# A change to a kernel

A Trainium2 kernel in raw Bass. Each change is traced through the code before it is run; then its result is given, and at the end why.

## The inputs

The reference program's inputs, by name, type and shape:

~~~text
x: float32 [6250, 128]
src: int32 [106250]
dst: int32 [106250]
edge_attr_16: float32 [106250, 16]
edge_attr_3: float32 [106250, 3]
edge_weight: float32 [106250]
edge_weight1: float32 [106250, 1]
L0_gnn_Wq: float32 [128, 128]
L0_gnn_bq: float32 [128]
L0_gnn_Wk: float32 [128, 128]
L0_gnn_bk: float32 [128]
L0_gnn_Wv: float32 [128, 128]
L0_gnn_bv: float32 [128]
L0_gnn_We1: float32 [128, 1]
L0_gnn_be1: float32 [128]
L0_gnn_We2: float32 [8, 128]
L0_gnn_be2: float32 [8]
L0_gnn_Wo: float32 [128, 128]
L0_gnn_bo: float32 [128]
L0_gnn_ln_g: float32 [128]
L0_gnn_ln_b: float32 [128]
L1_gnn_W_l: float32 [128, 128]
L1_gnn_b_l: float32 [128]
L1_gnn_W_r: float32 [128, 128]
L1_gnn_b_r: float32 [128]
L1_gnn_att: float32 [4, 32]
L1_gnn_bias: float32 [128]
L2_gnn_W: float32 [128, 128]
L2_gnn_att_src: float32 [128]
L2_gnn_att_dst: float32 [128]
L2_gnn_bias: float32 [128]
L2_gnn_gamma: float32 [128]
L2_gnn_beta: float32 [128]
L3_gnn_Wr0: float32 [128, 128]
L3_gnn_br0: float32 [128]
L3_gnn_Ws0: float32 [128, 128]
L3_gnn_Wr1: float32 [128, 128]
L3_gnn_br1: float32 [128]
L3_gnn_Ws1: float32 [128, 128]
~~~

## The kernel

This version passes the check below. Parts that the changes do not touch are left out, as marked.

~~~python
from contextlib import ExitStack, contextmanager
import concourse.bass as bass
from concourse import mybir
P = 128
N = 6250
E = 106250
D = 128
NB = 50
NP = NB * P
G = 7
R = 126
W = G * P
T = R * G
EP = T * P
SLOTS = 3
CB = 5
NC = NB // CB
assert EP >= E + N and NP >= N + P and R % SLOTS == 0 and R % 2 == 0 and NC * CB == NB and NC % 2 == 0
H0, H1 = 8, 4
HB = 50
# ... lines 21 to 30 left out
class Stage:
# ... lines 32 to 39 left out
    def ps(self, name, shape, dt=F32):
        return self.stack.enter_context(self.nc.psum_tensor(f"{self.name}_ps_{name}", shape, dt))
# ... lines 42 to 44 left out
        st = Stage(nc, name, stack)
# ... lines 46 to 55 left out
def pipelined(eng, rounds, slots, prepare, finish):
    def steps(i, more):
        for s in range(slots):
            if s + 1 < slots:
                prepare(i, s + 1)
            elif more:
                prepare(i + 1, 0)
            finish(i, s)
    prepare(0, 0)
    with eng.Fori(0, rounds - 1) as i:
        steps(i, True)
    steps(rounds - 1, False)
# ... lines 68 to 72 left out
def group(col, gi, width=1):
    return col[:, bass.ds(gi * (G * width), G * width)]
class Order:
    def __init__(self, nc, name, keep):
# ... lines 77 to 79 left out
        self.rel_rows = nc.dram_tensor(f"rel_rows_{name}", [R, 8, P], BF16).ap()
# ... lines 81 to 85 left out
        self.weight = sb("weight", [P, T])
# ... lines 87 to 90 left out
def constants(nc, keep, orders):
# ... lines 92 to 95 left out
    c.ident, c.ident_bf = sb("ident", [P, P]), sb("ident_bf", [P, P], BF16)
    c.lane, c.column = sb("lane", [P, 1]), sb("column", [P, P])
    c.before, c.after = sb("before", [P, P]), sb("after", [P, P])
    c.ones = sb("ones", [P, P])
    c.minus_pick = sb("minus_pick", [8, G, P], BF16)
    with stage(nc, "constants") as st:
        pick = st.sb("pick", [8, G, P])
        made, ones_ready, ident_ready, pick_ready, bf_ready = (
            st.sem(n) for n in ("made", "ones", "ident", "pick_ready", "bf"))
        with nc.Block() as block:
            @block.gpsimd
            def _(pool):
                pool.memset(c.ident[:], 0.0).then_inc(ident_ready, 1)
                pool.wait_ge(ident_ready, 1)
                pool.affine_select(out=c.ident[:], in_=c.ident[:], compare_op=ALU.not_equal, fill=1.0, base=0,
# ... lines 111 to 131 left out
            def _(dve):
                dve.wait_ge(ident_ready, 2)
                dve.wait_ge(made, 4)
                dve.tensor_copy(c.ident_bf[:], c.ident[:]).then_inc(bf_ready, 1)
# ... lines 136 to 141 left out
def sort_edges(nc, c, o, key_d, other_d, weight_d, real_d, counts, counted_before, count_next=None):
    with stage(nc, f"load_{o.name}") as st:
        key, other = st.sb("key", [P, T], I32), st.sb("other", [P, T], I32)
        weight, real = st.sb("weight", [P, T]), st.sb("real", [P, T])
# ... lines 146 to 155 left out
        ps_counts, ps_sums = st.ps("counts", [P, 512]), st.ps("sums", [P, 512])
# ... lines 157 to 159 left out
        with nc.Block() as block:
            @block.sync
            def _(sp):
                for buf, src in ((key, key_d), (other, other_d), (weight, weight_d), (real, real_d)):
# ... lines 164 to 166 left out
            def _(act):
                act.wait_ge(loaded, 64)
                for f, buf in enumerate((key, other, weight, real)):
                    act.copy(pay[:, :, f], buf[:]).then_inc(paid, 1)
                act.wait_ge(paid, 4)
                if not counted_before:
                    act.wait_ge(counted, 1)
                    act.copy(counts[:], ps_counts[:, 0:HB]).then_inc(copied, 1)
                    act.wait_ge(copied, 1)
            @block.vector
            def _(dve):
# ... lines 178 to 192 left out
                if not counted_before:
                    dve.sem_inc(hot_used, 2)
                    with dve.Fori(0, R // 2) as i:
# ... lines 196 to 209 left out
            def _(pe):
                pe.wait_ge(cleared, 1)
                pe.matmul(ps_counts[:, 0:HB], zero[:], zero[:, 0:HB], start=True, stop=True, skip_group_check=True)
                if not counted_before:
                    with pe.Fori(0, R // 2) as i:
                        for s in range(2):
                            gi = 2 * i + s
                            pe.wait_ge(hot_ready, 2 * gi + 2)
                            for j in range(G):
                                mm = pe.matmul(ps_counts[:, 0:HB], one_lo[:, s, :, j], one_hi[:, s, :, j],
                                               start=False, stop=True, skip_group_check=True)
                            mm.then_inc(hot_used, 1)
# ... lines 222 to 231 left out
        ps_lo, ps_key = st.ps("lo", [P, 8, P]), st.ps("key", [P, 8, P])
        ps_run, ps_look = st.ps("run", [P, 512]), st.ps("look", [P, G, 64])
# ... lines 234 to 242 left out
        with nc.Block() as block:
            @block.tensor
            def _(pe):
                def spread_keys(i, s):
                    gi = 2 * i + s
                    pe.wait_ge(keys_read, gi + 1)
                    for j in range(G):
                        col = bass.ds(gi * G + j, 1)
# ... lines 251 to 254 left out
                        mm = pe.matmul(ps_key[:, j, :], b, c.ident_bf[:], start=False, stop=True)
                    mm.then_inc(spread, 1)
# ... lines 257 to 275 left out
                pe.matmul(ps_run[:, 0:HB], c.ident[:], first[:], start=True, stop=True,
                          skip_group_check=True).then_inc(ran, 1)
                pipelined(pe, R // 2, 2, spread_keys, look_up)
            @block.scalar
            def _(act):
                with act.Fori(0, R // 2) as i:
                    for s in range(2):
                        gi = 2 * i + s
                        act.wait_ge(slot_free, gi + 1)
                        act.copy(pay_slot[:, s].rearrange("p g f -> p (g f)"),
                                 group(pay[:].rearrange("p t f -> p (t f)"), gi, 4)).then_inc(staged, 1)
                        for j in range(G):
                            k = (s * G + j) % 2
                            act.wait_ge(ran, gi * G + (j + 1))
                            act.copy(running[:, k, :], ps_run[:, 0:HB]).then_inc(snapped, 1)
            @block.vector
            def _(dve):
                def compare(i, s):
# ... lines 294 to 306 left out
                    for j in range(G):
                        dve.scalar_tensor_tensor(same[:, j, :], ps_key[:, j, :], pay[:, bass.ds(gi * G + j, 1), 0],
# ... lines 309 to 325 left out
                pipelined(dve, R // 2, 2, compare, place)
# ... lines 327 to 330 left out
            def _(pool):
                with pool.Fori(0, R // 2) as i:
                    for s in range(2):
# ... lines 334 to 337 left out
                        for j in range(G):
                            pool.indirect_dma_start(
                                o.payload, bass.IndirectOffsetOnAxis(ap=at_i[:, s, j:j + 1].bitcast(U32), axis=0),
                                pay_slot[:, s, j, :], None).then_inc(scattered[s], 16)
            @block.sync
            def _(sp):
                sp.sem_inc(slot_free, 2)
                with sp.Fori(0, R // 2) as i:
# ... lines 346 to 348 left out
    with stage(nc, f"rows_{o.name}") as st:
# ... lines 350 to 355 left out
        loaded, steps, based, based2, turned = (st.sem(n) for n in ("loaded", "steps", "based", "based2", "turned"))
        edge_keys = o.payload.rearrange("(r w) f -> r w f", w=W)
        ps_flag = st.ps("flag", [P, 2, P])
        with nc.Block() as block:
# ... lines 360 to 377 left out
            def _(dve):
# ... lines 379 to 388 left out
                link(dve.tensor_tensor(rel[:].rearrange("r (g e) -> r g e", e=P),
                                       key[:].rearrange("r (g e) -> r g e", e=P), over_tiles(firsts, P), ALU.subtract))
                link(dve.tensor_copy(rel_ones[:, 0:G, :], rel[:].rearrange("r (g e) -> r g e", e=P)))
                link(dve.tensor_tensor(o.start[:, 1:W], key[:, 1:W], key[:, 0:W - 1], ALU.not_equal))
                link(dve.tensor_tensor(o.start[:, 0:1], key[:, 0:1], last_key[0:R, :], ALU.not_equal))
                link(dve.tensor_tensor(o.end[:, 0:W - 1], key[:, 1:W], key[:, 0:W - 1], ALU.not_equal))
                link(dve.tensor_tensor(o.end[:, W - 1:W], key[:, W - 1:W], next_key[0:R, :], ALU.not_equal))
                link(dve.tensor_reduce(flag[:, 0:1], o.start[:], AX.X, ALU.max))
                link(dve.tensor_reduce(flag[:, 1:2], o.end[:], AX.X, ALU.max))
                dve.wait_ge(turned, 1)
                link(dve.tensor_copy(o.has_start[:], ps_flag[0:1, 0, 0:R]))
                link(dve.tensor_copy(o.has_end[:], ps_flag[0:1, 1, 0:R]))
            @block.tensor
            def _(pe):
                pe.wait_ge(steps, 14)
                pe.transpose(ps_flag[0:1, 0, 0:R], flag[:, 0:1], c.ident[0:R, 0:R])
                pe.transpose(ps_flag[0:1, 1, 0:R], flag[:, 1:2], c.ident[0:R, 0:R]).then_inc(turned, 1)
        rows_to_columns(nc, c, f"turn_{o.name}", [
            (rows[:, :, 1], [o.other[:, 0:T]]), (rel[:], [o.rel[:], o.rel_bf[:]]), (rows[:, :, 2], [o.weight[:]])])
        if o.real is not None:
            with stage(nc, f"real_{o.name}") as st2:
                done = st2.sem("done")
                with nc.Block() as block:
                    @block.vector
                    def _(dve):
                        dve.tensor_copy(o.real[:], rows[:, :, 3]).then_inc(done, 1)
                        dve.tensor_copy(o.length[:], rows[:, :, 2]).then_inc(done, 1)
                        dve.wait_ge(done, 2)
def rows_to_columns(nc, c, name, pairs):
    with stage(nc, name) as st:
        ps = st.ps("turn", [P, 2, 8, P])
        turned, copied = st.sem("turned"), st.sem("copied")
        with nc.Block() as block:
            @block.tensor
            def _(pe):
                done = 0
                for n, (row, cols) in enumerate(pairs):
                    if n >= 2:
                        pe.wait_ge(copied, sum(len(x) for _, x in pairs[:n - 1]))
                    for g in range(G):
                        mm = pe.transpose(ps[:, n % 2, g, 0:R], row[:, g * P:(g + 1) * P], c.ident[0:R, 0:R])
                    mm.then_inc(turned, 1)
            @block.scalar
            def _(act):
                for n, (row, cols) in enumerate(pairs):
                    act.wait_ge(turned, n + 1)
                    for col in cols:
                        act.copy(col.rearrange("p (r g) -> p g r", g=G),
                                 ps[:, n % 2, 0:G, 0:R]).then_inc(copied, 1)
                act.wait_ge(copied, sum(len(x) for _, x in pairs))
def load_weights(nc, name, loads):
    with stage(nc, name) as st:
        loaded = st.sem("loaded")
        with nc.Block() as block:
            @block.sync
            def _(sp):
                with nc.allow_non_contiguous_dma(reason="vectors across partitions, once"):
                    for dst, src in loads:
                        sp.dma_start(dst, src).then_inc(loaded, 16)
                sp.wait_ge(loaded, 16 * len(loads))
def spread_row(vec, n):
    return vec.rearrange("(o n) -> o n", o=1).to_broadcast([P, n])
def transpose_weights(nc, c, name, pairs):
    with stage(nc, name) as st:
        ps = st.ps("turn", [P, len(pairs), 512])
        turned, copied = st.sem("turned"), st.sem("copied")
        with nc.Block() as block:
            @block.tensor
            def _(pe):
                for n, (dst, src) in enumerate(pairs):
                    k, m = src.shape
                    pe.transpose(ps[0:m, n, 0:k], src, c.ident[0:k, 0:k]).then_inc(turned, 1)
            @block.vector
            def _(dve):
                for n, (dst, src) in enumerate(pairs):
                    k, m = src.shape
                    dve.wait_ge(turned, n + 1)
                    dve.tensor_copy(dst, ps[0:m, n, 0:k]).then_inc(copied, 1)
                dve.wait_ge(copied, len(pairs))
def node_tables(nc, c, name, x, weight, bias, out_w, tables, dots=None):
# ... lines 469 to 475 stand in the diff
        n_st = len(tables) + (dots is not None)
# ... lines 477 to 504 stand in the diff
                with dve.Fori(0, NC // 2) as i:
                    for s in range(2):
                        n = 2 * i + s
                        dve.wait_ge(multiplied, n + 3)
                        dve.wait_ge(slot_free, n + 1)
                        if bias is None:
                            dve.tensor_copy(y[:, s], ps_y[:, :, 0:out_w]).then_inc(y_ready, 1)
                        else:
                            dve.tensor_tensor(y[:, s], ps_y[:, :, 0:out_w], per_tile(bias, CB), ALU.add).then_inc(y_ready, 1)
                        if dots is not None:
                            dve.wait_ge(y_ready, n + 2)
                            dve.tensor_tensor(prod[:], y[:, s, :, 0:D], per_tile(dots[0], CB),
                                              ALU.mult).then_inc(dot_ready, 1)
                            dve.wait_ge(dot_ready, 2 * n + 1)
                            dve.tensor_reduce(dot[:, s], prod[:], AX.X, ALU.add).then_inc(dot_ready, 1)
            @block.sync
            def _(sp):
                sp.sem_inc(slot_free, 2)
                with sp.Fori(0, NC // 2) as i:
                    for s in range(2):
                        n = 2 * i + s
                        sp.wait_ge(y_ready, n + 2)
                        if dots is not None:
                            sp.wait_ge(dot_ready, 2 * n + 2)
                        for table, c0, w in tables:
                            sp.dma_start(table[bass.ds(n * (CB * P), CB * P), :].rearrange("(q p) d -> p q d", p=P),
                                         y[:, s, :, c0:c0 + w]).then_inc(stored[s], 16)
                        if dots is not None:
                            with nc.allow_non_contiguous_dma(reason="one value per node"):
                                sp.dma_start(dots[1][bass.ds(n * (CB * P), CB * P), :].rearrange("(q p) o -> p (q o)", p=P),
                                             dot[:, s]).then_inc(stored[s], 16)
                    for s in range(2):
                        sp.wait_ge(stored[s], (16 * n_st) * (i + 1))
                        sp.sem_inc(slot_free, 1)
def edge_scores(nc, c, o, name, table, table_w, window, window_w, spill, spill_at, scores, heads, mode, k):
    with stage(nc, name) as st:
        idx = st.sb("idx", [P, SLOTS, G], I32)
        rel = st.sb("rel", [P, SLOTS, G], BF16)
        rows = st.sb("rows", [P, SLOTS, G, table_w])
        win = st.sb("win", [P, SLOTS, G, window_w])
        hot_t = st.sb("hot_t", [P, SLOTS, G, P])
        prod, act_m = st.sb("prod", [P, G, D]), st.sb("act_m", [P, G, D])
        red = st.sb("red", [P, G * heads])
        ps_rel, ps_x = st.ps("rel", [P, 8, P]), st.ps("x", [P, 8, P])
        (idx_staged, rel_staged, spread, hot_ready, expanded, consumed, reduced, scored, spill_done, pool_go, multiplied,
         leaked) = (
            st.sem(n) for n in ("idx_staged", "rel_staged", "spread", "hot_ready", "expanded", "consumed", "reduced",
                                "scored", "spill_done", "pool_go", "multiplied", "leaked"))
        gathered, win_loaded, spilled = ([st.sem(f"{n}{s}") for s in range(SLOTS)]
                                         for n in ("gathered", "win_loaded", "spilled"))
        bias_mode = mode == "dot"
        if bias_mode:
            length = st.sb("length", [P, SLOTS, G])
            hidden, warm = st.sb("hidden", [P, G, P]), st.sb("warm", [P, 1])
            warmed = st.sem("warmed")
            ps_len, ps_bias = st.ps("len", [P, 8, P]), st.ps("bias", [P, G, H0])
            len_staged, len_spread, hid_ready, biased = (
                st.sem(n) for n in ("len_staged", "len_spread", "hid_ready", "biased"))
        with nc.Block() as block:
            @block.scalar
            def _(act):
                def columns_and_windows(i, s):
                    gi = SLOTS * i + s
                    act.wait_ge(consumed, gi + 1)
                    act.copy(rel[:, s], group(o.rel_bf, gi)).then_inc(rel_staged, 1)
                    if bias_mode:
                        act.copy(length[:, s], group(o.weight, gi)).then_inc(len_staged, 1)
                    _, base = nc.values_load_multi_w_load_instructions(
                        o.base[0:1, bass.ds(gi * 8, 8)], engines=[act.engine], min_val=0, max_val=N,
                        skip_runtime_bounds_check_because="keys are node numbers")
                    with nc.allow_non_contiguous_dma(reason="a row of one value per node"):
                        for j in range(G):
                            act.dma_start(win[:, s, j, :], window[bass.ds(base[j], P), :]).then_inc(win_loaded[s], 16)
                def hidden_layer(i, s):
                    gi = SLOTS * i + s
                    if bias_mode:
                        act.wait_ge(len_spread, gi + 1)
                        act.wait_ge(biased, gi + 1)
                        act.activation(hidden[:], ps_len[:, 0:G, :], ACT.Silu, bias=k["be1"],
                                       scale=k["we1"]).then_inc(hid_ready, 1)
# ... lines 585 to 588 left out
                pipelined(act, R // SLOTS, SLOTS, columns_and_windows, hidden_layer)
            @block.gpsimd
            def _(pool):
                with pool.Fori(0, R // SLOTS) as i:
                    for s in range(SLOTS):
# ... lines 594 to 598 left out
                        for j in range(G):
                            pool.indirect_dma_start(
                                rows[:, s, j, :], None, table,
                                bass.IndirectOffsetOnAxis(ap=idx[:, s, j:j + 1].bitcast(U32), axis=0)
                            ).then_inc(gathered[s], 16)
            @block.sync
            def _(sp):
                sp.sem_inc(spill_done, SLOTS)
                with sp.Fori(0, R // SLOTS) as i:
                    for s in range(SLOTS):
                        gi = SLOTS * i + s
                        sp.wait_ge(gathered[s], (16 * G) * (i + 1))
                        sp.dma_start(spill[bass.ds(gi * P, P), :].rearrange("p (g d) -> p g d", g=G),
# ... lines 612 to 618 left out
            def _(pe):
                def spread_columns(i, s):
# ... lines 621 to 623 left out
                    for j in range(G):
                        mm = pe.matmul(ps_rel[:, j, :], rel[:, s, j:j + 1].to_broadcast([P, P]), c.ident_bf[:],
                                       start=True, stop=True)
                    mm.then_inc(spread, 1)
                    if bias_mode:
                        pe.wait_ge(len_staged, gi + 1)
                        pe.wait_ge(hid_ready, gi + 1)
                        for j in range(G):
                            mm = pe.matmul(ps_len[:, j, :], length[:, s, j:j + 1].to_broadcast([P, P]), c.ident[:],
                                           start=True, stop=True)
                        mm.then_inc(len_spread, 1)
                def expand_windows(i, s):
# ... lines 636 to 639 left out
                    for j in range(G):
                        mm = pe.matmul(ps_x[:, j, 0:window_w], hot_t[:, s, j, :], win[:, s, j, :], start=True, stop=True)
                    mm.then_inc(expanded, 1)
                    if bias_mode:
                        pe.wait_ge(hid_ready, gi + 2)
                        pe.wait_ge(scored, gi + 1)
                        for j in range(G):
                            mm = pe.matmul(ps_bias[:, j, :], hidden[:, j, :], k["we2t"], start=True, stop=True)
                        mm.then_inc(biased, 1)
                if bias_mode:
                    pe.sem_inc(biased, 1)
                pipelined(pe, R // SLOTS, SLOTS, spread_columns, expand_windows)
            @block.vector
            def _(dve):
# ... lines 654 to 658 left out
                def score(i, s):
# ... lines 660 to 664 left out
                    out = scores[:, bass.ds(gi * (G * heads), G * heads)]
# ... lines 666 to 675 left out
                    elif mode == "gat2":
# ... lines 677 to 680 left out
                        dve.tensor_tensor(prod[:], act_m[:], per_tile(k["att"]), ALU.mult).then_inc(multiplied, 1)
                        dve.wait_ge(multiplied, gi + 1)
                        dve.tensor_reduce(out, prod[:].rearrange("p g (h d) -> p (g h) d", h=heads),
                                          AX.X, ALU.add).then_inc(scored, 1)
                    else:
                        dve.tensor_tensor(prod[:], rows[:, s], per_tile(k["att"]), ALU.mult).then_inc(multiplied, 1)
                        dve.wait_ge(multiplied, gi + 1)
# ... lines 688 to 698 left out
                pipelined(dve, R // SLOTS, SLOTS, one_hot, score)
                dve.wait_ge(scored, R + 1)
def weighted_sum(nc, c, o, name, acc, alpha, heads, spill=None, table=None):
    with stage(nc, name) as st:
# ... lines 703 to 705 left out
        ps_sum = st.ps("sum", [P, SLOTS, 8, P])
# ... lines 707 to 712 left out
        if spill is not None:
            ps_diff = st.ps("diff", [P, 8, P])
# ... lines 715 to 718 left out
        def messages(eng, i, s):
            w = alpha[:, bass.ds((SLOTS * i + s) * (G * heads), G * heads)]
# ... lines 721 to 723 left out
        with nc.Block() as block:
            if spill is not None:
                @block.sync
                def _(sp):
                    with sp.Fori(0, R // SLOTS) as i:
                        for s in range(SLOTS):
                            sp.wait_ge(differed[s], i + 1)
                            sp.dma_start(rel_rows[:, s, :], o.rel_rows[bass.ds(SLOTS * i + s, 1)]
                                         .rearrange("r g e -> (r g) e")).then_inc(rel_loaded[s], 16)
                            sp.wait_ge(ready[s], i + 1)
                            sp.dma_start(rows[:, s].rearrange("p g d -> p (g d)"),
                                         spill[bass.ds((SLOTS * i + s) * P, P), :]).then_inc(loaded[s], 16)
                @block.gpsimd
                def _(pool):
                    for s in range(SLOTS):
                        pool.sem_inc(ready[s], 1)
                    with pool.Fori(0, R // SLOTS) as i:
# ... lines 741 to 748 left out
                def _(act):
                    with act.Fori(0, R // SLOTS) as i:
# ... lines 751 to 758 left out
            else:
                @block.scalar
                def _(act):
                    with act.Fori(0, R // SLOTS) as i:
                        for s in range(SLOTS):
                            act.wait_ge(ready[s], i + 1)
                            act.copy(idx[:, s], group(o.other, SLOTS * i + s)).then_inc(idx_staged[s], 1)
                @block.gpsimd
                def _(pool):
                    with pool.Fori(0, R // SLOTS) as i:
                        for s in range(SLOTS):
                            pool.wait_ge(idx_staged[s], i + 1)
                            pool.sem_inc(pool_go, 1)
                            for j in range(G):
                                pool.indirect_dma_start(
                                    rows[:, s, j, :], None, table,
                                    bass.IndirectOffsetOnAxis(ap=idx[:, s, j:j + 1].bitcast(U32), axis=0)
                                ).then_inc(loaded[s], 16)
            @block.vector
            def _(dve):
# ... lines 779 to 783 left out
                def first_keys(gi, groups):
                    _, base = nc.values_load_multi_w_load_instructions(
                        o.base[0:1, bass.ds(gi * 8, groups * 8)], engines=[dve.engine], min_val=0, max_val=N,
                        skip_runtime_bounds_check_because="keys are node numbers")
                    return base
                def add(i, s, base=None):
                    base = base or first_keys(SLOTS * i + s, 1)
                    dve.wait_ge(summed[s], i + 2)
                    for j in range(G):
                        at = parts[j % 2][:, bass.ds(base[j], P)]
# ... lines 794 to 802 left out
                if spill is None:
                    for s in range(SLOTS):
                        dve.sem_inc(ready[s], 1)
                    pipelined(dve, R // SLOTS, SLOTS, gathered_messages, add)
                else:
                    with dve.Fori(0, R // SLOTS) as i:
# ... lines 809 to 816 left out
            def _(pe):
                def differences(i, s):
# ... lines 819 to 821 left out
                    for g0, g1 in ((0, 4), (4, G)):
                        mm = pe.matmul(ps_diff[:, g0:g1, :], rel_rows[:, s, :], c.minus_pick[:, g0:g1, :],
                                       start=True, stop=True)
                    mm.then_inc(differed[s], 1)
                def sums(i, s):
# ... lines 827 to 830 left out
                    for j in range(G):
                        mm = pe.matmul(ps_sum[:, s, j, :], msg[:, s, j, :], hot[:, s, j, :], start=True, stop=True)
                    mm.then_inc(summed[s], 1)
                for s in range(SLOTS):
                    pe.sem_inc(summed[s], 1)
                if spill is None:
                    with pe.Fori(0, R // SLOTS) as i:
                        for s in range(SLOTS):
                            sums(i, s)
                else:
# ... lines 841 to 843 left out
                    pipelined(pe, R // SLOTS, SLOTS, differences, sums)
def segment_softmax(nc, c, o, name, scores, heads, first, spare):
    with stage(nc, name) as st:
# ... lines 847 to 857 left out
        ps_row, ps_col, ps_turn = st.ps("row", [P, 512]), st.ps("col", [P, 512]), st.ps("turn", [P, 2, 8, P])
        ps_flags = [ps_row[0:heads, n * P:n * P + R] for n in (2, 3)]
        (steps, turned, copied, flags_spread, last_ready, row_turned, row_ready, col_turned, exp_in, exp_out, max_in, max_t,
         diag_ready, max_all, inverse_ready, scaled, back, out) = (
            st.sem(n) for n in ("steps", "turned", "copied", "flags_spread", "last_ready", "row_turned", "row_ready",
# ... lines 863 to 866 left out
        with nc.Block() as block:
            @block.tensor
            def _(pe):
                for to, flag in zip(ps_flags, (o.has_start, o.has_end)):
                    pe.matmul(to, c.ones[0:1, 0:heads], flag[:], start=True, stop=True).then_inc(flags_spread, 1)
                for h in range(heads):
                    if h >= 2:
                        pe.wait_ge(copied, h - 1)
                    for t in range(G):
                        mm = pe.transpose(ps_turn[0:R, h % 2, t, :], cols[:, t, h, :], c.ident[:])
                    mm.then_inc(turned, 1)
                if first:
                    pe.wait_ge(max_in, 1)
                    pe.transpose(ps_row[0:heads, 0:R], col_max[:], c.ident[0:R, 0:R]).then_inc(max_t, 1)
# ... lines 881 to 883 left out
                for n in range(n_carry):
                    pe.wait_ge(last_ready, n + 1)
                    pe.transpose(ps_row[0:heads, 0:R], last[:], c.ident[0:R, 0:R]).then_inc(row_turned, 1)
                    pe.wait_ge(row_ready, n + 1)
                    row = chain_row[:, 0:R] if n % 2 == 0 else chain_row[:, 1:R + 1]
                    pe.transpose(ps_col[0:R, 0:heads], row, c.ident[0:heads, 0:heads]).then_inc(col_turned, 1)
                pe.wait_ge(copied, heads)
                for h in range(heads):
# ... lines 892 to 894 left out
                    for t in range(G):
                        mm = pe.transpose(ps_turn[:, h % 2, t, 0:R], e[:, h, t * P:(t + 1) * P], c.ident[0:R, 0:R])
                    mm.then_inc(back, 1)
            @block.scalar
            def _(act):
                for h in range(heads):
                    act.wait_ge(turned, h + 1)
                    act.copy(e[:, h].rearrange("r (g j) -> r g j", g=G), ps_turn[0:R, h % 2, 0:G, :]).then_inc(copied, 1)
# ... lines 903 to 908 left out
                for h in range(heads):
                    act.wait_ge(back, h + 1)
                    act.copy(cols[:, :, h, :], ps_turn[:, h % 2, 0:G, 0:R]).then_inc(out, 1)
# ... lines 912 to 919 left out
            def _(dve):
# ... lines 921 to 955 left out
                if first:
# ... lines 957 to 966 left out
                    link(dve.tensor_scalar(max_diag[:], c.ident[0:heads, 0:heads], head_max[:, 0:1], None, ALU.mult))
# ... lines 968 to 1008 left out
            def _(dve):
                link = Chain(dve, steps)
                link(dve.memset(half_pi[:], two_pi / 4))
                link(dve.tensor_scalar(u[:], o.length[:], 0.5 / CUTOFF, None, ALU.mult))
                link(dve.tensor_copy(ui[:], u[:]))
                link(dve.tensor_copy(v[:], ui[:]))
                link(dve.tensor_tensor(u[:], u[:], v[:], ALU.subtract))
                link(dve.scalar_tensor_tensor(u[:], u[:], -1.0, u[:], ALU.mult, ALU.max))
                link(dve.tensor_scalar(v[:], u[:], -1.0, 1.0, ALU.mult, ALU.add))
                link(dve.tensor_tensor(u[:], u[:], v[:], ALU.min))
                dve.sem_inc(turn_ready, 1)
                link(dve.tensor_scalar(inside[:], o.length[:], CUTOFF, 0.5, ALU.is_lt, ALU.mult))
                dve.wait_ge(sined, 1)
                link(dve.scalar_tensor_tensor(cut[:], v[:], 1.0, inside[:], ALU.add, ALU.mult))
            @block.scalar
            def _(act):
                act.wait_ge(turn_ready, 1)
                act.activation(v[:], u[:], ACT.Sin, bias=half_pi[:, 0:1], scale=-two_pi).then_inc(sined, 1)
                act.wait_ge(sined, 1)
def batch_norm_relu(nc, acc, k):
    with stage(nc, "batch_norm") as st:
        sq = st.sb("sq", [P, N])
        m, scale, ss = st.sb("m", [P, 1]), st.sb("scale", [P, 1]), st.sb("ss", [P, 1])
        steps, centred, squared, scaled, out = (st.sem(n) for n in ("steps", "centred", "squared", "scaled", "out"))
        var_ready, rooted = st.sem("var_ready"), st.sem("rooted")
        a = acc[:, 0:N]
        with nc.Block() as block:
            @block.vector
            def _(dve):
                link = Chain(dve, steps)
                link(dve.tensor_scalar(a, a, k["bias"], None, ALU.add))
                link(dve.tensor_reduce(m[:], a, AX.X, ALU.add))
                link(dve.tensor_scalar(m[:], m[:], 1.0 / N, None, ALU.mult))
                link(dve.tensor_scalar(a, a, m[:, 0:1], None, ALU.subtract))
                dve.sem_inc(centred, 1)
                dve.wait_ge(squared, 1)
                link(dve.tensor_scalar(scale[:], ss[:], 1.0 / N, LN_EPS, ALU.mult, ALU.add))
                link(dve.reciprocal(m[:], scale[:]))
                dve.sem_inc(var_ready, 1)
                dve.wait_ge(rooted, 1)
                link(dve.tensor_tensor(scale[:], scale[:], k["gamma"], ALU.mult))
                dve.sem_inc(scaled, 1)
            @block.scalar
            def _(act):
                act.wait_ge(centred, 1)
                act.activation(sq[:], a, ACT.Square, accum_out=ss[:, 0:1]).then_inc(squared, 1)
                act.wait_ge(squared, 1)
                act.wait_ge(var_ready, 1)
                act.activation(scale[:], m[:], ACT.Sqrt).then_inc(rooted, 1)
                act.wait_ge(scaled, 1)
                act.activation(a, a, ACT.Relu, bias=k["beta"], scale=scale[:, 0:1]).then_inc(out, 1)
                act.wait_ge(out, 1)
def node_update(nc, c, name, acc, x, mode, k):
    with stage(nc, name) as st:
        at, h, y = (st.sb(n, [P, 2, CB, D]) for n in ("at", "h", "y"))
        stats, mv = st.sb("stats", [P, 2, CB, 6]), st.sb("mv", [P, 2, CB, 2])
        ve, inverse, rs = (st.sb(n, [P, 2, CB]) for n in ("ve", "inverse", "rs"))
        var_ready, rs_ready, stats_go = st.sem("var_ready"), st.sem("rs_ready"), st.sem("stats_go")
        ps_y = st.ps("y", [P, 2, 8, P])
        at_ready, multiplied, steps, product_used = (
            st.sem(n) for n in ("at_ready", "multiplied", "steps", "product_used"))
        own = mode in ("conv", "last")
        if own:
            xs, xt, z = (st.sb(n, [P, 2, CB, D]) for n in ("xs", "xt", "z"))
            ps_t = st.ps("t", [P, 2, 8, P])
            xs_ready, turned, xt_ready, z_ready, z_free = (
                st.sem(n) for n in ("xs_ready", "turned", "xt_ready", "z_ready", "z_free"))
            stored = [st.sem(f"stored{s}") for s in range(2)]
        store = {"conv": k.get("table"), "last": k.get("out")}.get(mode)
        n_norms = {"attend": 2, "plain": 1, "conv": 0, "last": 1}[mode]
        n_steps = (2 * {"attend": 5, "plain": 1 + (k.get("b") is not None), "conv": 3, "last": 3}[mode]
                   + n_norms * (4 * CB + 5))
        with nc.Block() as block:
            @block.scalar
            def _(act):
                def operands(i, _):
                    for s in range(2):
                        n = 2 * i + s
                        act.wait_ge(multiplied, n + 1)
                        act.copy(at[:, s].rearrange("p q d -> p (q d)"),
# ... lines 1089 to 1095 stand in the diff
                        act.wait_ge(var_ready, i * n_norms + (l + 1))
                        act.activation(rs[:], inverse[:], ACT.Sqrt).then_inc(rs_ready, 1)
                pipelined(act, NC // 2, 1, operands, roots)
            @block.tensor
# ... lines 1100 to 1113 stand in the diff
                            out_q = ps_y[:, s, q, :]
                            if mode == "plain":
                                mm = pe.transpose(out_q, at[:, s, q, :], c.ident[:])
                            elif mode == "attend":
                                mm = pe.matmul(out_q, at[:, s, q, :], k["w"], start=True, stop=True)
                            else:
                                pe.matmul(out_q, at[:, s, q, :], k["wr"], start=True, stop=False)
                                mm = pe.matmul(out_q, xt[:, s, q, :], k["ws"], start=False, stop=True)
                        mm.then_inc(multiplied, 1)
            @block.vector
            def _(dve):
                dve.sem_inc(product_used, 1)
                with dve.Fori(0, NC // 2) as i:
                    count, norms = [0], [0]
                    def link(*several):
                        for ins in several:
                            count[0] += 1
                            ins.then_inc(steps, 1)
                        dve.wait_ge(steps, i * n_steps + count[0])
                    def both(step):
                        link(*[step(s) for s in range(2)])
                    def layer_norm(dst, src):
                        blocks = [(s, q) for s in range(2) for q in range(CB)]
                        link(*[dve.bn_stats(stats[:, s, q, :], src(s)[:, q, :]) for s, q in blocks])
                        dve.sem_inc(stats_go, 1)
                        link(*[dve.bn_aggr(mv[:, s, q, :], stats[:, s, q, :]) for s, q in blocks])
                        link(dve.tensor_scalar(ve[:], mv[:, :, :, 1], LN_EPS, None, ALU.add))
                        norms[0] += 1
                        dve.reciprocal(inverse[:], ve[:]).then_inc(var_ready, 1)
                        both(lambda s: dve.tensor_tensor(dst(s), src(s), over_tiles(mv[:, s, :, 0], D), ALU.subtract))
                        dve.wait_ge(rs_ready, i * n_norms + norms[0])
                        both(lambda s: dve.tensor_tensor(dst(s), dst(s), over_tiles(rs[:, s], D), ALU.mult))
                    xb = lambda s: x[:, bass.ds((2 * i + s) * CB, CB), :]
                    h_of, y_of = (lambda s: h[:, s]), (lambda s: y[:, s])
                    product = lambda s: ps_y[:, s, 0:CB, :]
                    dve.wait_ge(multiplied, 2 * i + 4)
                    if k.get("b") is not None:
                        both(lambda s: dve.tensor_tensor(h[:, s], ps_y[:, s, 0:CB, :], per_tile(k["b"], CB), ALU.add))
                        dve.sem_inc(product_used, 1)
                        product = h_of
                    if mode == "attend":
                        both(lambda s: dve.tensor_tensor(y[:, s], product(s), xb(s), ALU.add))
                        layer_norm(h_of, y_of)
                        both(lambda s: dve.tensor_tensor(y[:, s], h[:, s], per_tile(k["g"], CB), ALU.mult))
                        both(lambda s: dve.tensor_tensor(h[:, s], y[:, s], per_tile(k["be"], CB), ALU.add))
                        both(lambda s: dve.tensor_tensor(y[:, s], h[:, s], xb(s), ALU.add))
                        layer_norm(xb, y_of)
                    elif mode == "plain":
                        both(lambda s: dve.tensor_tensor(y[:, s], product(s), xb(s), ALU.add))
                        if k.get("b") is None:
                            dve.sem_inc(product_used, 1)
                        layer_norm(xb, y_of)
                    elif mode == "conv":
                        dve.wait_ge(z_free, 2 * i + 2)
                        both(lambda s: dve.tensor_scalar(k["nodes"][:, bass.ds((2 * i + s) * CB, CB), :], product(s), 0.0,
                                                         None, ALU.max))
                        both(lambda s: dve.tensor_scalar(z[:, s], product(s), 0.0, None, ALU.max))
                        dve.sem_inc(z_ready, 2)
                    else:
                        both(lambda s: dve.tensor_scalar(y[:, s], product(s), 0.0, None, ALU.max))
                        both(lambda s: dve.tensor_tensor(h[:, s], y[:, s], xb(s), ALU.add))
                        dve.wait_ge(z_free, 2 * i + 2)
                        layer_norm(lambda s: z[:, s], h_of)
                        dve.sem_inc(z_ready, 2)
                    assert count[0] == n_steps, (mode, count[0], n_steps)
            if store is not None:
                @block.sync
                def _(sp):
                    sp.sem_inc(z_free, 2)
                    with sp.Fori(0, NC // 2) as i:
                        for s in range(2):
                            n = 2 * i + s
                            sp.wait_ge(z_ready, n + 1)
                            sp.dma_start(store[bass.ds(n * (CB * P), CB * P), :].rearrange("(q p) d -> p q d", p=P),
                                         z[:, s]).then_inc(stored[s], 16)
                        for s in range(2):
                            sp.wait_ge(stored[s], 16 * (i + 1))
                            sp.sem_inc(z_free, 1)
def gnn_kernel(nc, out, x_in, src, dst, length, edge_weight, real, p):
    with ExitStack() as keep:
# ... lines 1194 to 1270 left out
        weighted_sum(nc, c, by_dst, "sum3", acc, by_dst.weight, 1, table=x_table)
        node_update(nc, c, "conv0", acc, x, "conv",
                    {"own": x, "wr": conv_w[:, 0], "ws": conv_w[:, 1], "b": conv_b[:, 0], "nodes": h_nodes,
# ... lines 1274 to 1276 left out
        node_update(nc, c, "conv1", acc, x, "last",
                    {"own": h_nodes, "wr": conv_w[:, 2], "ws": conv_w[:, 3], "b": conv_b[:, 1], "out": out})
# ... lines 1279 to 1299 left out
def kernel(**inputs):
# ... lines 1301 to 1308 left out
    nothing = np.zeros(EP - E, np.float32)
    x = np.asarray(inputs["x"])
    arrays = {
# ... lines 1312 to 1315 left out
        "weight": columns(inputs["edge_weight"], nothing),
# ... lines 1317 to 1325 left out
    gnn_kernel(nc, out, aps["x"], aps["src"], aps["dst"], aps["length"], aps["weight"], aps["real"],
# ... lines 1327 to 1329 left out
~~~

## The check

Each version is built for the chip and then run in the instruction-level simulator with its race detector on. The run must end, and the outputs must be finite and agree with the reference within bounds. A version can fail by a data race, a semaphore race, a deadlock, NaN or inf, wrong values, a read of memory that it has not written, or a refusal by the build. The simulator fills memory that was never written with NaN and refuses most reads of bytes that still belong to an earlier tile.

## Change 1, to the kernel above

~~~diff
--- before.py
+++ after.py
@@ -469,7 +469,8 @@
     with stage(nc, name) as st:
         xs, xt, y = st.sb("xs", [P, 2, CB, D]), st.sb("xt", [P, 2, CB, D]), st.sb("y", [P, 2, CB, out_w])
         prod, dot = st.sb("prod", [P, CB, D]), st.sb("dot", [P, 2, CB])
-        ps_t, ps_y = st.ps("t", [P, 8, P]), st.ps("y", [P, CB, 512])
+        ps_t, ps_y = st.ps("t", [P, 12, P]), st.ps("y", [P, CB, 512])
+        turned_at = lambda s: ps_t[:, s * CB:(s + 1) * CB, :]
         xs_ready, turned, xt_ready, multiplied, y_ready, dot_ready, slot_free = (
             st.sem(n) for n in ("xs_ready", "turned", "xt_ready", "multiplied", "y_ready", "dot_ready", "slot_free"))
         stored = [st.sem(f"stored{s}") for s in range(2)]
@@ -477,28 +478,30 @@
         with nc.Block() as block:
             @block.scalar
             def _(act):
-                with act.Fori(0, NC // 2) as i:
-                    for s in range(2):
-                        n = 2 * i + s
-                        act.wait_ge(multiplied, n + 1)
-                        act.copy(xs[:, s], x[:, bass.ds(n * CB, CB), :]).then_inc(xs_ready, 1)
-                        act.wait_ge(turned, n + 1)
-                        act.copy(xt[:, s], ps_t[:, 0:CB, :]).then_inc(xt_ready, 1)
+                def rows_in(i, s):
+                    act.copy(xs[:, s], x[:, bass.ds((2 * i + s) * CB, CB), :]).then_inc(xs_ready, 1)
+                def turned_in(i, s):
+                    n = 2 * i + s
+                    act.wait_ge(turned, n + 1)
+                    act.wait_ge(multiplied, n + 1)
+                    act.copy(xt[:, s], turned_at(s)).then_inc(xt_ready, 1)
+                pipelined(act, NC // 2, 2, rows_in, turned_in)
             @block.tensor
             def _(pe):
+                def turns(i, s):
+                    pe.wait_ge(xs_ready, 2 * i + s + 1)
+                    for q in range(CB):
+                        mm = pe.transpose(turned_at(s)[:, q, :], xs[:, s, q, :], c.ident[:])
+                    mm.then_inc(turned, 1)
+                def products(i, s):
+                    n = 2 * i + s
+                    pe.wait_ge(xt_ready, n + 1)
+                    pe.wait_ge(y_ready, n + 1)
+                    for q in range(CB):
+                        mm = pe.matmul(ps_y[:, q, 0:out_w], xt[:, s, q, :], weight, start=True, stop=True)
+                    mm.then_inc(multiplied, 1)
                 pe.sem_inc(multiplied, 2)
-                with pe.Fori(0, NC // 2) as i:
-                    for s in range(2):
-                        n = 2 * i + s
-                        pe.wait_ge(xs_ready, n + 1)
-                        for q in range(CB):
-                            mm = pe.transpose(ps_t[:, q, :], xs[:, s, q, :], c.ident[:])
-                        mm.then_inc(turned, 1)
-                        pe.wait_ge(xt_ready, n + 1)
-                        pe.wait_ge(y_ready, n + 1)
-                        for q in range(CB):
-                            mm = pe.matmul(ps_y[:, q, 0:out_w], xt[:, s, q, :], weight, start=True, stop=True)
-                        mm.then_inc(multiplied, 1)
+                pipelined(pe, NC // 2, 2, turns, products)
             @block.vector
             def _(dve):
                 dve.sem_inc(y_ready, 1)
@@ -1089,7 +1092,9 @@
                                  acc[:, bass.ds(n * (CB * P), CB * P)]).then_inc(at_ready, 1)
                         if own:
                             act.copy(xs[:, s], k["own"][:, bass.ds(n * CB, CB), :]).then_inc(xs_ready, 1)
-                            act.wait_ge(turned, n + 1)
+                    if own:
+                        for s in range(2):
+                            act.wait_ge(turned, 2 * i + s + 1)
                             act.copy(xt[:, s], ps_t[:, s, 0:CB, :]).then_inc(xt_ready, 1)
                 def roots(i, _):
                     for l in range(n_norms):
@@ -1100,14 +1105,16 @@
             def _(pe):
                 pe.sem_inc(multiplied, 2)
                 with pe.Fori(0, NC // 2) as i:
+                    if own:
+                        for s in range(2):
+                            pe.wait_ge(xs_ready, 2 * i + s + 1)
+                            for q in range(CB):
+                                mm = pe.transpose(ps_t[:, s, q, :], xs[:, s, q, :], c.ident[:])
+                            mm.then_inc(turned, 1)
                     for s in range(2):
                         n = 2 * i + s
                         pe.wait_ge(at_ready, n + 1)
                         if own:
-                            pe.wait_ge(xs_ready, n + 1)
-                            for q in range(CB):
-                                mm = pe.transpose(ps_t[:, s, q, :], xs[:, s, q, :], c.ident[:])
-                            mm.then_inc(turned, 1)
                             pe.wait_ge(xt_ready, n + 1)
                         pe.wait_ge(product_used, i + 1)
                         for q in range(CB):
~~~

### Trace

1. The hunks, in order.
   - node_tables allocation: `ps_t` grows from `[P, 8, P]` to `[P, 12, P]`, and `turned_at(s)` names tiles 5s to 5s+4.
   - node_tables ScalarE: the loop becomes `pipelined(act, NC // 2, 2, rows_in, turned_in)`, touching `xs`, `xt`, `ps_t`, `xs_ready`, `turned`, `multiplied`, `xt_ready`.
   - node_tables TensorE: `turns` and `products` under `pipelined`, touching `ps_t`, `ps_y`, `y_ready`.
   - node_update ScalarE: the `turned` waits and `xt` copies move to a second loop over s.
   - node_update TensorE: both transposes move ahead of both products.

2. Space. `ps_t` takes 12 * 128 * 4 = 6144 bytes per partition, three 2 KiB banks. `ps_y` takes 5 * 512 * 4 = 10240 bytes, five banks. The sum is 16384 bytes, exactly the 16 KiB of PSUM. Does another tensor hold PSUM at that time? The printed allocations are all stage-scoped, and `weighted_sum` with `ps_sum` (12288) plus `ps_diff` (4096) also fills 16384, so no kept PSUM tensor competes. `ps_y` can start at byte 6144, a bank boundary. The space closes.

3. Tile addresses. A `ps_t` tile is 512 bytes, so four fill a bank. `turned_at(0)` is tiles 0 to 4: bytes 0 to 2559, banks 0 and 1 of the tensor. `turned_at(1)` is tiles 5 to 9: bytes 2560 to 5119, banks 1 and 2. No single transpose output crosses a bank: tile 4 starts at byte 2048 and tile 8 at 4096. The slots do not overlap in bytes, but tile 4 of slot 0 and tiles 5, 6, 7 of slot 1 lie in one bank. All 128 partitions are used by each, so all four quadrants coincide. Whether two engines work there together depends on the schedule.

4. The ScalarE order from `pipelined` with two slots is `rows_in(0,0)`, `rows_in(0,1)`, `turned_in(0,0)`, `rows_in(1,0)`, `turned_in(0,1)`, and so on. The TensorE order is `turns(0,0)`, `turns(0,1)`, `products(0,0)`, `turns(1,0)`, `products(0,1)`. With NC = 10, `rounds` is 5; the last call `steps(4, False)` omits the next prepare, so each side makes 10 preparations and 10 finishes.

5. Can it deadlock? `turns(0,0)` needs `xs_ready` 1 and `turns(0,1)` needs 2; both row copies carry no waits before them. `turned_in(0,0)` waits for `turned` 1 and `multiplied` 1, the latter seeded to 2. `products(0,0)` needs `xt_ready` 1 and `y_ready` 1, seeded by `dve.sem_inc(y_ready, 1)`. Then `multiplied` is 3 and VectorE's `dve.wait_ge(multiplied, n + 3)` passes for n = 0. At n = 4 `turned_in` needs `multiplied` 5, which is after product 2; at n = 9 it needs 10, after product 7. Both precede on TensorE. No cycle.

6. Are bytes overwritten early? `rows_in(1,0)` rewrites `xs[:, 0]` after `turned_in(0,0)` waited for `turned` 1, so its transposes have read it. `rows_in(1,1)` follows `turned_in(0,1)`, which waited for 2. `turned_in(1,0)` rewrites `xt[:, 0]` after `multiplied` 3, product 0. `turns(1,0)` rewrites `turned_at(0)` after `products(0,0)` waited for `xt_ready` 1, the copy's completion. For `ps_y`, `products` n waits `y_ready` n + 1, the evacuation of n - 1. Byte hazards close.

7. Now the shared bank from step 3. The first trip is followed. `turned_in(0,0)` is released when `turns(0,0)` raises `turned` to 1; it runs `act.copy(xt[:, s], turned_at(s))` and reads tiles 0 to 4, thus bank 1 for tile 4. TensorE's next work is `turns(0,1)`, whose only wait is `pe.wait_ge(xs_ready, 2 * i + s + 1)` with value 2. That count comes from `rows_in(0,1)`, which ScalarE issues before `turned_in(0,0)`. Is the copy's completion needed before the transposes into tiles 5, 6, 7? The copy raises `xt_ready`, and TensorE waits on that only in `products(0,0)`, after `turns(0,1)`. In the other direction the copy waits for `turned` 1, not 2. Nothing orders the two.

8. The other half of the cycle: `turned_in(0,1)` reads tiles 5 to 9 once `turned` is 2 and `multiplied` is 2. `turns(1,0)` writes tile 4 in bank 1 after `xt_ready` 1 and `xs_ready` 3; `rows_in(1,0)` stands before `turned_in(0,1)` on ScalarE. `xt_ready` 2 is awaited only by `products(0,1)`, after `turns(1,0)`. So this pair is unordered too, and it recurs in middle trips. In the last trip `turned_in(4,0)` against `turns(4,1)` repeats step 7.

9. Does sharing a bank at different addresses matter? The Trainium skill's page "PSUM — Partial Sum Buffer" says that two different engines in one bank and quadrant collide even at disjoint columns, that the hardware raises an error instead of arbitrating, and that readers may get wrong data. TensorE writing beside a ScalarE read is one of the pairs it lists. The removed loop held TensorE at `xt_ready` n + 1 before any later transpose, so that order is gone. The suspicion stands.

10. node_update. `ps_t` there is `[P, 2, 8, P]`, 4096 bytes a slot: slot 0 uses banks 0 and 1 of it, slot 1 banks 2 and 3. ScalarE reading one while TensorE writes the other does not share a bank. TensorE trip i + 1 rewrites slots only after both `xt_ready` waits of trip i. ScalarE rewrites `xs` and `xt` after `multiplied` 2i + 3 and 2i + 4, the products of trip i. Both `xs` copies precede the first `turned` wait, so the two leading transposes can run. `product_used` is still awaited before the products. This part closes.

11. Weighing: counts, bytes, capacity and node_update hold. The failing place is node_tables, where ScalarE's read of tile 4 and TensorE's writes of tiles 5 to 7 fall in one bank with no order, from the first trip on. The forecast is a PSUM bank conflict reported as a race, before any wrong value reaches an output.

Verdict before the run: it fails with a data race (chance of passing: 6 in 100).

### Result

The version failed with a data race.

~~~text
PsumBankConflict: PSUM bank conflict (core 0): Activation READ(qkv_ps_t) and the earlier PE WRITE(qkv_ps_t) both use PSUM bank 1, partitions 0-31, and nothing orders them: the earlier instruction is PE instruction #6216 and engine Activation is only synchronized with PE instructions through #6213.
Prior Instruction I-1433 :  PE Matmult out=[dt.float32@qkv_ps_t_set+896:[[1536, 128], [1, 128]]] in=[dt.float32@const_ident_set:[[128, 128], [1, 128]], dt.float32@qkv_xs_set+896:[[1280, 128], [1, 128]]] start_tensor_calc=True stop_tensor_calc=True is_transpose=True tile_size=(128, 128) tile_position=(0, 0) 
Current Instruction I-1384 : ACT TensorCopy wait:S[qkv_multiplied]>=R[Activation_tmp_1372] out=[dt.float32@qkv_xt_set:[[1280, 128], [1, 640]]] in=[dt.float32@qkv_ps_t_set:[[1536, 128], [1, 640]]]  update:S[qkv_xt_ready]++1
~~~

## Trying a fix

Step 7 found it: PE's write at `qkv_ps_t_set+896`, tile 7 of slot 1, shares PSUM bank 1 with Activation's five-tile read, synchronized only through PE #6213, not #6216. Each `turns` must await the previous copy; PSUM has no fourth bank for separate slots.

~~~diff
--- before.py
+++ after.py
@@ -490,4 +490,5 @@
             def _(pe):
                 def turns(i, s):
+                    pe.wait_ge(xt_ready, 2 * i + s + 1)
                     pe.wait_ge(xs_ready, 2 * i + s + 1)
                     for q in range(CB):
@@ -496,5 +497,5 @@
                 def products(i, s):
                     n = 2 * i + s
-                    pe.wait_ge(xt_ready, n + 1)
+                    pe.wait_ge(xt_ready, n + 2)
                     pe.wait_ge(y_ready, n + 1)
                     for q in range(CB):
@@ -502,4 +503,5 @@
                     mm.then_inc(multiplied, 1)
                 pe.sem_inc(multiplied, 2)
+                pe.sem_inc(xt_ready, 1)
                 pipelined(pe, NC // 2, 2, turns, products)
             @block.vector
~~~

With the seed, `turns` n waits for n finished copies and `products` n for n + 1. Copy n already follows `turns` n, so reads and writes of `ps_t` alternate, and transposes still precede the previous product. The risk is a deadlock: copy n needs `turns` n and product n - 2, both earlier on TensorE than `turns` n + 1, so no cycle appears. The seed by the waiting engine resembles `hot_used`. A hidden second fault remains possible but seems unlikely. Chance of passing: 92 in 100.

The patched version passed the check.

The run confirms that waiting for the previous copy removes the conflict in the simulator; the patched version was not run on a chip. The patch cures the fault but gives up the overlap of copy n with `turns` n + 1. For slot 0 the wait could stand before tile 4, its only tile in the shared bank, so "Each `turns` must await the previous copy" asks for more order than the rule does; that placement was not run. The forecast's likeness to `hot_used` is partly a guess: no printed line shows VectorE waiting on it.

## Why change 1 failed

The rule comes from the Trainium skill's page "PSUM — Partial Sum Buffer": two different engines may not be in one bank and quadrant at once, even at disjoint columns. Before the change, TensorE waited for each copy's `xt_ready` before it issued the next transposes. On a chip the run would go wrong if the accesses overlap: the page reports the error `PSUM_COLLISION` and that colliding readers mostly get wrong data.

The trace in hindsight. Step 7 decided it, on step 3's tile arithmetic, and both hold. The second pair, in step 8, is not named by the message and was not run separately; the patched version orders it too, since its `turns` waits for the previous copy. Step 11's "from the first trip on" is sound by the code, though the message does not name the trip. The node_update rewrite that step 10 closed stays in the patched version, so the passing run agrees with that step in the simulator.

To carry over. When one PSUM buffer is split into slots so that two engines can work in different slots at once, compute each slot's banks in bytes: accesses of the two engines that share a 2 KiB bank and a quadrant must still be ordered, even at disjoint columns and even if both are reads.
